# A change to a kernel

A Trainium2 kernel in raw Bass. Each change is traced through the code before it is run; then its result is given, and at the end why.

## The inputs

From the reference program:

~~~python
kernel_name = 'mk_vit_tower_cls_d1_tok_img768_r4_59e121'
~~~

The reference program's inputs, by name, type and shape:

~~~text
x: float32 [4, 3, 512, 192]
cls_tok: float32 [1, 1, 192]
L0_tok_freq_bands: float32 [6]
L0_tok_W: float32 [192, 6912]
L0_attn_norm1_w: float32 [192]
L0_attn_norm2_w: float32 [192]
L0_attn_wq: float32 [192, 512]
L0_attn_wk: float32 [192, 512]
L0_attn_wv: float32 [192, 192]
L0_attn_wo: float32 [192, 192]
L0_attn_bo: float32 [192]
L0_attn_u_param: float32 [8, 64]
L0_attn_v_param: float32 [8, 64]
L0_attn_w_pos: float32 [8, 64, 32]
L0_attn_w1: float32 [192, 384]
L0_attn_b1: float32 [384]
L0_attn_w2: float32 [384, 192]
L0_attn_b2: float32 [192]
L0_ffn_W1_w: float32 [192, 576]
L0_ffn_W1_b: float32 [576]
L0_ffn_W2_w: float32 [192, 192]
L0_ffn_W2_b: float32 [192]
L0_ffn_r_w: float32 [192, 8]
L0_ffn_r_b: float32 [8]
L0_ffn_fc_w: float32 [8, 192, 768]
L0_ffn_fc_b: float32 [8, 768]
L0_ffn_proj_w: float32 [8, 768, 192]
L0_ffn_proj_b: float32 [8, 192]
L0_ffn_ln1_w: float32 [192]
L0_ffn_ln1_b: float32 [192]
L0_ffn_ln2_w: float32 [192]
L0_ffn_ln2_b: float32 [192]
~~~

## The kernel

This version passes the check below. Parts that the changes do not touch are left out, as marked.

~~~python
from contextlib import ExitStack
import numpy as np
import concourse.bass as bass
from concourse import mybir
ALU = mybir.AluOpType
ACT = mybir.ActivationFunctionType
AX = mybir.AxisListType
F32 = mybir.dt.float32
F32R = mybir.dt.float32r
BF16 = mybir.dt.bfloat16
U32 = mybir.dt.uint32
B = 4
N = 512
L = N + 1
D = 192
DC = D // 2
BANDS = 6
XK = 3 * D
PADL = L + 1
HALF = PADL // 2
WINS = 2 * B
TOK = B * PADL
TILE = 103
TILES = [(t * TILE, min(TILE, L - t * TILE)) for t in range(5)]
NT = len(TILES)
# ... lines 26 to 29 left out
G4 = 4
# ... lines 31 to 36 left out
TWO_PI = 6.283185307179586
EPS = 1e-5
# ... lines 39 to 45 left out
def embed_phase(nc, s):
    NF = 3
    QW = [0, 4, 12, 28, 2 * NU]
    sem = s.sem
    x_in, w_in, const_in = [sem(f"x_in{c}") for c in range(5)], [sem(f"w_in{q}") for q in range(4)], sem("const_in")
    set_done, scaled, rounded_done, turn_done, aturn_done = (
        sem("set_done"), sem("scaled"), sem("rounded_done"), sem("turn_done"), sem("aturn_done"))
# ... lines 53 to 55 left out
    with ExitStack() as ctx:
        sb = lambda n, sh, dt=F32: ctx.enter_context(nc.sbuf_tensor(n, sh, dt))
# ... lines 58 to 68 left out
        sums = [s.bank[i] for i in range(4)]
        flip = [s.bank[4 + i] for i in range(2)]
        block = ctx.enter_context(nc.Block(no_gpsimd_drain=True))
        @block.sync
        def _(sp):
            sp.dma_start(freq[:, :], s.d["freq_cols"]).then_inc(const_in, 16)
            for c in range(5):
                sp.dma_start(x[:, c, 0, :], s.d["xT"][0, c]).then_inc(x_in[c], 16)
                if c < 4:
                    sp.dma_start(w[:, QW[c]:QW[c + 1], :],
                                 s.d["tok_wT"][QW[c]:QW[c + 1]].rearrange("k p n -> p k n")).then_inc(w_in[c], 16)
            sp.dma_start(s.ident[:, :], s.d["ident"]).then_inc(const_in, 16)
            sp.dma_start(cls_col[:, :], s.d["cls_cols"]).then_inc(const_in, 16)
            sp.wait_ge(zero_set, 1)
            for r in range(s.RING):
                sp.dma_start(s.shear[r, 0:TILE], zero[:, :]).then_inc(zeroed, 16)
            with sp.Fori(1, B) as b:
                for c in range(5):
                    sp.wait_ge(x_in[c], b * 16)
                    sp.dma_start(x[:, c, bass.ds(b, 1), :], s.d["xT"][bass.ds(b, 1), c].rearrange("b p n -> p b n")
                                 ).then_inc(x_in[c], 16)
            sp.wait_ge(zeroed, 16 * s.RING)
        @block.gpsimd
        def _(pool):
            pool.memset(zero[:, :], 0.0).then_inc(zero_set, 1)
        @block.vector
        def _(dve):
            dve.memset(half_pi[:, :], TWO_PI / 4).then_inc(set_done, 1)
            dve.memset(s.hT[:, :, :, L:PADL], 0.0).then_inc(set_done, 1)
            dve.wait_ge(const_in, 48)
            for b in range(B):
                dve.tensor_copy(s.hT[:, :, b, 0:1], cls_col[:, :].unsqueeze(2)).then_inc(set_done, 1)
            with dve.Fori(0, B) as b:
                for u, (c, f) in enumerate(UNITS):
# ... lines 103 to 107 left out
                    dve.tensor_scalar(n, xc, freq[:, u:u + 1], MAGIC, ALU.mult, ALU.add).then_inc(scaled, 1)
                    dve.wait_ge(scaled, b * NU + u + 1)
                    dve.tensor_scalar(n, n, MAGIC, None, ALU.subtract).then_inc(rounded_done, 1)
# ... lines 111 to 113 left out
                    dve.scalar_tensor_tensor(out=t, in0=xc, scalar=freq[:, u:u + 1], in1=n,
                                             op0=ALU.mult, op1=ALU.subtract).then_inc(turn_done, 1)
# ... lines 116 to 124 left out
                for c in range(2):
                    dve.wait_ge(flipped, b * 2 + c + 1)
                    dve.tensor_copy(s.hT[:, c, bass.ds(b, 1), 1:L], flip[c][0:DC, :].unsqueeze(1)).then_inc(embedded, 1)
        @block.scalar
        def _(act):
            act.wait_ge(set_done, 1)
            with act.Fori(0, B) as b:
                for u in range(NU):
                    act.wait_ge(turn_done, b * NU + u + 1)
                    act.wait_ge(feat_free, b * NU + u + 1)
                    act.activation(feat[:, u % NF, 0, :], turn[:, u % NF, :], ACT.Sin,
                                   scale=TWO_PI).then_inc(sin_done, 1)
                    act.wait_ge(aturn_done, b * NU + u + 1)
                    act.activation(feat[:, u % NF, 1, :], aturn[:, u % NF, :], ACT.Sin,
                                   bias=half_pi[:, :], scale=-TWO_PI).then_inc(cos_done, 1)
        @block.tensor
        def _(pe):
            pe.wait_ge(const_in, 48)
            pe.sem_inc(feat_free, NF)
            with pe.Fori(0, B) as b:
                for u in range(NU):
# ... lines 146 to 148 left out
                    for j, done in enumerate((sin_done, cos_done)):
                        pe.wait_ge(done, b * NU + u + 1)
# ... lines 151 to 156 left out
                    if u < NU - 1:
                        mm.then_inc(feat_free, 1)
                for c in range(2):
                    for m in range(4):
                        pe.wait_ge(tokens_done, b * 4 + m + 1)
                        mm = pe.transpose(flip[c][0:DC, 128 * m:128 * m + 128],
                                          tokens[:, m, DC * c:DC * c + DC], s.ident[:, :])
                    mm.then_inc(flipped, 1)
                pe.wait_ge(sums_done, b * 4 + 4)
                pe.sem_inc(feat_free, 1)
                pe.wait_ge(embedded, b * 2 + 2)
def win(t, w):
# ... lines 169 to 279 stand in the diff
    LAG = 4
    LATE = 3
    RT, MR, TT = 4, 5, LATE + 1
    SLOTS = G4 + 1
    SUMMING = range(G4 * NT + LATE, G4 * NT + LATE + NT)
    score_pair = lambda g: 0 if SUMMING[0] - 1 <= g <= SUMMING[-1] + 1 else g % 2
    last_in_pair = [max([e for e in range(g) if score_pair(e) == score_pair(g)], default=None) for g in range(NG)]
    slot = lambda h: h if h < SLOTS else h - SLOTS
    by_vector = lambda g: g >= AHEAD and g % 2 == 1
    vector_parts = lambda n: max(0, (n - AHEAD) // 2)
    scalar_parts = lambda n: n - vector_parts(n)
    RING = s.RING
    sem = lambda n: s.sem(f"a_{n}")
# ... lines 293 to 304 left out
    PRODS = [("p", 0), ("p", 1), ("q", 0), ("k", 0), ("v", (0, 1)), ("v", (2, 3)), ("v", (4,))] + [
# ... lines 306 to 314 left out
    first_parts = lambda n: sum({"v": 0, "p": 1}.get(kind, 2) for kind, _ in PRODS[:n])
    NHI = first_parts(NP)
    with ExitStack() as ctx:
        sb = lambda n, sh, dt=F32: ctx.enter_context(nc.sbuf_tensor(f"a_{n}", sh, dt))
# ... lines 319 to 324 left out
        h1 = sb("h1", [DC + 1, 2, PADL])
# ... lines 326 to 332 left out
        bias = sb("bias", [TILE, MR, PADL])
# ... lines 334 to 339 left out
        on = sb("on", [128, 2, PADL])
        pairs = [(s.bank[2 * i], s.bank[2 * i + 1]) for i in range(4)]
        psum2 = lambda i, rows=128: s.psum[0:rows, 2 * i:2 * i + 2, 0:HALF]
        halves = lambda ap: ap.rearrange("p (w n) -> p w n", w=2)
        block = ctx.enter_context(nc.Block(no_gpsimd_drain=True))
        @block.sync
        def _(sp):
            for dst, src in ((wqT, s.d["a_wqT"]), (wpos, s.d["a_wpos"]), (wv[:], s.d["a_wv"]), (wq[:], s.d["a_wq"]), (wk[:], s.d["a_wk"]),
                             (wo[:], s.d["a_wo"]), (bo[:], s.d["a_bo"]), (rest[0:3 * NPOS], s.d["a_table"])):
                sp.dma_start(dst, src).then_inc(const_in, 16)
            def stack(i, hg):
                sp.wait_ge(part3, i * 2 + hg + 1)
                for j in range(G4):
                    for part in range(3):
                        sp.dma_start(qpos[NPOS * part:NPOS * part + NPOS, hg * G4 + j, :],
                                     parts[NPOS * j:NPOS * j + NPOS, hg, part, :]).then_inc(stacked[hg], 16)
            def image(b, more):
                for g in range(NG + LAG):
# ... lines 358 to 369 left out
                    if g >= LAG:
# ... lines 371 to 378 left out
                        sp.dma_start(bias[0:r, h % MR, 0:L],
# ... lines 380 to 391 left out
        def _(pool):
            pool.memset(bias[:, :, L:PADL], -BIG).then_inc(pad_set, 1)
# ... lines 394 to 398 left out
            def third_part(i, p):
# ... lines 400 to 402 left out
                pool.tensor_tensor(parts[:, p, 2, :], rest[:, :], parts[:, p, 1, :], ALU.subtract).then_inc(part3, 1)
            def image(b, more):
                for g in range(NG):
# ... lines 406 to 408 left out
                    pool.tensor_scalar(row, row, inv[0:TILES[g % NT][1], g % TT:g % TT + 1], 1.0, ALU.mult,
                                       ALU.mult).then_inc(weighed, 1)
# ... lines 411 to 418 left out
        def _(pe):
# ... lines 420 to 426 left out
            def product(i, n, pair, between=lambda w: None, windows=(0, 1)):
                kind, p = PRODS[n]
                for w in windows:
                    out = pairs[pair][w]
                    for c in range(2):
                        rows = DC + c
                        if kind == "v":
                            if w < len(p):
                                i0, r = TILES[p[w]]
                                mm = pe.matmul(out[0:r, 0:H1 * VW], h1[0:rows, c, i0:i0 + r], wv[0:rows, c, :],
# ... lines 437 to 445 left out
            def image(b, more):
# ... lines 447 to 454 left out
                def position(g):
# ... lines 456 to 461 left out
                    if h % G4 == 0 and t == 0:
                        pe.wait_ge(stacked[h // G4], 16 * 3 * G4 * (b + 1))
# ... lines 464 to 495 left out
                def values(hg, w, jb, tiles, score_tile):
# ... lines 497 to 500 left out
                    rows = TILES[jb][1]
# ... lines 502 to 569 left out
        def _(act):
            def take(i, n, pair):
                kind, p = PRODS[n]
# ... lines 573 to 576 left out
                if kind == "p":
                    if not isinstance(i, int):
                        act.wait_ge(stacked[p], 16 * 3 * G4 * i)
# ... lines 580 to 583 left out
                for e in range(2):
                    dst = (q if kind == "q" else kh)[0:DK1, 2 * p + e, 0:PADL]
                    act.copy(halves(dst), whole[DK1 * e:DK1 * e + DK1]).then_inc(hi_done, 1)
            def repeat(i, n):
                kind, p = PRODS[n]
# ... lines 589 to 593 left out
            def image(b, more):
# ... lines 595 to 600 left out
                def put(g):
# ... lines 602 to 605 left out
                    src = s.psum[0:TILE, 6, 0:3 * TILE].rearrange("p (j n) -> p j n", j=3)[:, :, 0:r]
                    act.copy(probsT[:, slot(g // NT), 0:3, i0:i0 + r], src).then_inc(put_a, 1)
                def weigh(g):
                    i0, r = TILES[g % NT]
                    act.wait_ge(biased, b * NG + g + 1)
                    act.activation(scores[0:r, g % TT, 0:PADL], scores[0:r, g % TT, 0:PADL], ACT.Exp,
                                   bias=least[0:r, g % TT:g % TT + 1], scale=-1.0,
                                   accum_out=total[0:r, g % TT:g % TT + 1]).then_inc(exp_done, 1)
                def values_copy(hg, w):
                    act.wait_ge(values_done, b * 4 + hg * 2 + w + 1)
                    act.copy(on[:, hg, w * HALF:w * HALF + HALF], pairs[1][w][:, 0:HALF]).then_inc(values_out, 1)
# ... lines 617 to 651 left out
        def _(dve):
# ... lines 653 to 658 left out
            def load_image(i):
                dve.tensor_copy(h1[:, :, :], s.h1T[:, :, bass.ds(i, 1), :].rearrange("p c b n -> p c (b n)")).then_inc(image_in, 1)
            def take(i, n, pair):
                kind, p = PRODS[n]
# ... lines 663 to 696 left out
            def image(b, more):
# ... lines 698 to 714 left out
                def put(g):
# ... lines 716 to 719 left out
                    src = s.psum[0:TILE, 7, 0:2 * TILE].rearrange("p (j n) -> p j n", j=2)[:, :, 0:r]
                    dve.tensor_copy(probsT[:, slot(g // NT), 3:5, i0:i0 + r], src).then_inc(put_d, 1)
                def invert(g):
                    dve.wait_ge(exp_done, b * NG + g + 1)
                    rows = slice(0, TILES[g % NT][1])
                    dve.reciprocal(inv[rows, g % TT:g % TT + 1], total[rows, g % TT:g % TT + 1]).then_inc(total_inv, 1)
# ... lines 726 to 755 left out
def mlp_phase(nc, s):
    sem = lambda n: s.sem(f"m_{n}")
# ... lines 758 to 760 left out
    with ExitStack() as ctx:
        sb = lambda n, sh, dt=F32: ctx.enter_context(nc.sbuf_tensor(f"m_{n}", sh, dt))
        w1, w2, b2 = sb("w1", [DC + 1, 2, FF1]), sb("w2", [128, MC, D]), sb("b2", [DC, 2])
        hidden = sb("hidden", [128, 2, MC, HALF])
        block = ctx.enter_context(nc.Block(no_gpsimd_drain=True))
        @block.sync
        def _(sp):
            for dst, src in ((w1, s.d["m_w1"]), (w2, s.d["m_w2"]), (b2, s.d["m_b2"])):
                sp.dma_start(dst[:], src).then_inc(const_in, 16)
            sp.dma_start(s.hT[:, :, :, :], s.h_kept).then_inc(kept_in, 16)
# ... lines 771 to 797 left out
        def _(act):
            for w in range(WINS):
                for m in range(MC):
                    act.wait_ge(up_done, w * MC + m + 1)
                    if w >= 2:
                        act.wait_ge(down_done, 2 * (w - 1))
                    act.activation(hidden[:, w % 2, m, :], s.bank[3 * (w % 2) + m][:, 0:HALF], ACT.Gelu).then_inc(gelu_done, 1)
        @block.vector
        def _(dve):
            dve.wait_ge(const_in, 48)
            dve.wait_ge(kept_in, 16)
            for w in range(WINS):
                for c in range(2):
                    y, h = win(s.yT, w)[:, c, :], win(s.hT, w)[:, c, :]
                    dve.wait_ge(down_done, 2 * w + c + 1)
                    dve.scalar_tensor_tensor(out=y, in0=s.bank[6 + c][0:DC, 0:HALF], scalar=b2[:, c:c + 1], in1=y,
                                             op0=ALU.add, op1=ALU.add).then_inc(added, 1)
                    dve.wait_ge(added, 2 * w + c + 1)
                    dve.tensor_tensor(h, h, y, ALU.add).then_inc(summed, 1)
def channel_attention_phase(nc, s):
    sem = lambda n: s.sem(f"c_{n}")
    (const_in, set_done, image_in, qk_done, qk_out, gram_done, masked, exp_done, inverted, weighed, turned, turned_out,
     v_done, v_out, o_done, o_out, stored, loaded, flipped, flipped_out, out_done, added) = (
        sem("const_in"), sem("set_done"), sem("image_in"), sem("qk_done"), sem("qk_out"), sem("gram_done"),
        sem("masked"), sem("exp_done"), sem("inverted"), sem("weighed"), sem("turned"), sem("turned_out"),
# ... lines 823 to 826 left out
    with ExitStack() as ctx:
        sb = lambda n, sh, dt=F32: ctx.enter_context(nc.sbuf_tensor(f"c_{n}", sh, dt))
# ... lines 829 to 837 left out
        rows = sb("rows", [TILE, NT, D])
# ... lines 839 to 842 left out
        block = ctx.enter_context(nc.Block(no_gpsimd_drain=True))
        @block.sync
        def _(sp):
            for dst, src in ((w1, s.d["c_w1"]), (w2, s.d["c_w2"]), (b2, s.d["c_b2"]), (mask, s.d["c_mask"])):
                sp.dma_start(dst[:], src).then_inc(const_in, 16)
            with sp.Fori(0, B) as b:
                for c in range(2):
                    sp.wait_ge(o_out, b * 2 + c + 1)
                    to = scratch[bass.ds(b, 1), DC * L * c:DC * L * (c + 1)].rearrange("b (p n) -> (b p) n", n=L)
                    sp.dma_start(to, oT[:, c, 0:L]).then_inc(stored, 16)
            with sp.Fori(0, B) as b:
                sp.wait_ge(stored, 2 * 16 * B)
                for t, (i0, r) in enumerate(TILES):
                    sp.dma_start(rows[0:r, t, :], scratch[bass.ds(b, 1), D * i0:D * (i0 + r)].rearrange(
                        "b (p n) -> (b p) n", n=D)).then_inc(loaded, 16)
                sp.wait_ge(flipped, b * 2 + 2)
                stand_alone(sp, passed)
        @block.tensor
        def _(pe):
            pe.wait_ge(const_in, 64)
            with pe.Fori(0, B) as b:
# ... lines 864 to 884 left out
                for c in range(2):
                    pe.wait_ge(weighed, b * 2 + c + 1)
                    pe.transpose(s.bank[6 + c][0:DC, 0:DC], weights[:, c, :], s.ident[0:DC, 0:DC]).then_inc(turned, 1)
# ... lines 888 to 911 left out
        def _(act):
            with act.Fori(0, B) as b:
                for c in range(2):
                    act.wait_ge(v_done, b * 2 + c + 1)
                    act.copy(halves(vT[:, c, :]), psum2(1 + c, DC)).then_inc(v_out, 1)
                for c in range(2):
                    act.wait_ge(masked, b * 2 + c + 1)
                    act.activation(weights[:, c, :], weights[:, c, :], ACT.Exp, bias=least[:, c:c + 1], scale=-1.0,
                                   accum_out=total[:, c:c + 1]).then_inc(exp_done, 1)
                for c in range(2):
                    act.wait_ge(o_done, b * 2 + c + 1)
                    act.copy(halves(oT[:, c, :]), psum2(1 + c, DC)).then_inc(o_out, 1)
                act.wait_ge(stored, 2 * 16 * (b + 1))
        @block.vector
        def _(dve):
            dve.memset(z[DC:DC + 1, :, :], 1.0).then_inc(set_done, 1)
            dve.memset(o[:, :, L:PADL], 0.0).then_inc(set_done, 1)
            dve.wait_ge(const_in, 64)
            with dve.Fori(0, B) as b:
                dve.wait_ge(set_done, 2)
                dve.tensor_copy(z[0:DC, :, :], s.yT[:, :, bass.ds(b, 1), :].rearrange("p c b n -> p c (b n)")).then_inc(image_in, 1)
                for t, (i0, r) in enumerate(TILES):
                    dve.wait_ge(qk_done, b * NT + t + 1)
                    dve.tensor_copy(qk[0:r, t, :], s.bank[t % 2][0:r, 0:2 * D]).then_inc(qk_out, 1)
# ... lines 936 to 940 left out
                for c in range(2):
                    dve.wait_ge(exp_done, b * 2 + c + 1)
                    dve.reciprocal(inv[:, c:c + 1], total[:, c:c + 1]).then_inc(inverted, 1)
                    dve.wait_ge(inverted, b * 2 + c + 1)
                    dve.tensor_scalar(weights[:, c, :], weights[:, c, :], inv[:, c:c + 1], None, ALU.mult).then_inc(weighed, 1)
                for c in range(2):
                    dve.wait_ge(turned, b * 2 + c + 1)
                    dve.tensor_copy(weightsT[:, c, :], s.bank[6 + c][0:DC, 0:DC]).then_inc(turned_out, 1)
            with dve.Fori(0, B) as b:
                for c in range(2):
                    dve.wait_ge(flipped, b * 2 + c + 1)
                    dve.tensor_copy(o[:, c, 0:3 * TILE], s.bank[2 * c][0:DC, 0:3 * TILE])
                    dve.tensor_copy(o[:, c, 3 * TILE:L], s.bank[2 * c + 1][0:DC, 0:L - 3 * TILE]).then_inc(flipped_out, 1)
# ... lines 954 to 958 left out
def global_norm_phase(nc, s, tag, t, weight_cols, bias_cols):
    sem = lambda n: s.sem(f"{tag}_{n}")
    (const_in, set_done, summed, mean_done, mean_out, squared, var_done, root_done, scale_a, scale_b, shift_a, shift_b,
     normed) = (sem("const_in"), sem("set_done"), sem("summed"), sem("mean_done"), sem("mean_out"), sem("squared"),
                sem("var_done"), sem("root_done"), sem("scale_a"), sem("scale_b"), sem("shift_a"), sem("shift_b"),
                sem("normed"))
    COUNT = B * L * D
    with ExitStack() as ctx:
        sb = lambda n, sh, dt=F32: ctx.enter_context(nc.sbuf_tensor(f"{tag}_{n}", sh, dt))
        weight, bias = sb("weight", [DC, 2]), sb("bias", [DC, 2])
        mean_w, var_w, eps = sb("mean_w", [DC, DC]), sb("var_w", [DC, DC]), sb("eps", [DC, 1])
        sums, squares = sb("sums", [DC, B]), sb("squares", [DC, B])
        mean, neg_mean, rstd = sb("mean", [DC, 1]), sb("neg_mean", [DC, 1]), sb("rstd", [DC, 1])
        scale, shift = sb("scale", [DC, 2]), sb("shift", [DC, 2])
        sq = sb("sq", [DC, 2, B, L])
        m_ps, v_ps = s.bank[0][0:DC, 0:B], s.bank[1][0:DC, 0:B]
        block = ctx.enter_context(nc.Block(no_gpsimd_drain=True))
        @block.sync
        def _(sp):
            sp.dma_start(weight[:, :], weight_cols).then_inc(const_in, 16)
            sp.dma_start(bias[:, :], bias_cols).then_inc(const_in, 16)
        @block.tensor
        def _(pe):
            pe.wait_ge(set_done, 3)
            pe.wait_ge(summed, B)
            pe.matmul(m_ps, mean_w[:, :], sums[:, :], start=True, stop=True).then_inc(mean_done, 1)
            pe.wait_ge(squared, B)
            pe.matmul(v_ps, var_w[:, :], squares[:, :], start=True, stop=True).then_inc(var_done, 1)
        @block.vector
        def _(dve):
            dve.memset(mean_w[:, :], 1.0 / COUNT).then_inc(set_done, 1)
            dve.memset(var_w[:, :], 1.0 / (COUNT - 1)).then_inc(set_done, 1)
            dve.memset(eps[:, :], 1e-12).then_inc(set_done, 1)
            for b in range(B):
                dve.tensor_reduce(sums[:, b:b + 1], t[0:DC, :, b, 0:L], AX.XY, ALU.add).then_inc(summed, 1)
            dve.wait_ge(mean_done, 1)
            dve.tensor_reduce(mean[:, :], m_ps, AX.X, ALU.add).then_inc(mean_out, 1)
            dve.wait_ge(mean_out, 1)
            dve.tensor_scalar(neg_mean[:, :], mean[:, :], -1.0, None, ALU.mult).then_inc(mean_out, 1)
            dve.wait_ge(var_done, 1)
            dve.tensor_reduce(rstd[:, :], v_ps, AX.X, ALU.add).then_inc(mean_out, 1)
            dve.wait_ge(root_done, 1)
            dve.reciprocal(rstd[:, :], rstd[:, :]).then_inc(scale_a, 1)
            dve.wait_ge(scale_a, 1)
            dve.wait_ge(const_in, 32)
            dve.tensor_scalar(scale[:, :], weight[:, :], rstd[:, :], None, ALU.mult).then_inc(scale_b, 1)
            dve.wait_ge(scale_b, 1)
            dve.scalar_tensor_tensor(out=shift[:, :], in0=scale[:, :], scalar=neg_mean[:, :], in1=bias[:, :],
                                     op0=ALU.mult, op1=ALU.add).then_inc(shift_b, 1)
            dve.wait_ge(shift_b, 1)
            dve.tensor_scalar(t[0:DC, 1, :, :], t[0:DC, 1, :, :], scale[:, 1:2], shift[:, 1:2],
                              ALU.mult, ALU.add).then_inc(normed, 1)
        @block.scalar
        def _(act):
            act.wait_ge(mean_out, 2)
            for b in range(B):
                act.activation(sq[:, :, b, :], t[0:DC, :, b, 0:L], ACT.Square, bias=neg_mean[:, :],
                               accum_out=squares[:, b:b + 1]).then_inc(squared, 1)
            act.wait_ge(mean_out, 3)
            act.activation(rstd[:, :], rstd[:, :], ACT.Sqrt, bias=eps[:, :]).then_inc(root_done, 1)
            act.wait_ge(shift_b, 1)
            act.activation(t[0:DC, 0, :, :], t[0:DC, 0, :, :], ACT.Identity, bias=shift[:, 0:1],
                           scale=scale[:, 0:1]).then_inc(normed, 1)
def experts_phase(nc, s):
    sem = lambda n: s.sem(f"e_{n}")
    (const_in, set_done, summed, averaged, scores_done, scores_out, ranked, indexed, negated, exp_done, inverted,
     gated, spread, spread_out, index_in) = (
        sem("const_in"), sem("set_done"), sem("summed"), sem("averaged"), sem("scores_done"), sem("scores_out"),
        sem("ranked"), sem("indexed"), sem("negated"), sem("exp_done"), sem("inverted"), sem("gated"), sem("spread"),
# ... lines 1028 to 1032 left out
    with ExitStack() as ctx:
        sb = lambda n, sh, dt=F32: ctx.enter_context(nc.sbuf_tensor(f"e_{n}", sh, dt))
        rw, pick = sb("rw", [DC + 1, 2, EXPERTS]), sb("pick", [B, B, DC])
        mean = sb("mean", [DC + 1, 2, B])
# ... lines 1037 to 1048 left out
        psum2 = lambda i, n=128: s.psum[0:n, 2 * i:2 * i + 2, 0:HALF]
        halves = lambda ap: ap.rearrange("p (w n) -> p w n", w=2)
        block = ctx.enter_context(nc.Block(no_gpsimd_drain=True))
        @block.sync
        def _(sp):
            sp.dma_start(rw[:], s.d["e_rw"]).then_inc(const_in, 16)
            sp.dma_start(pick[:], s.d["e_pick"]).then_inc(const_in, 16)
            sp.wait_ge(indexed, 1)
            sp.dma_start(index_row.rearrange("a (p n) -> a p n", p=B), index[:, :]).then_inc(index_in, 16)
            sp.wait_ge(index_in, 16)
            with sp.Fori(0, B) as b:
                for k in range(TOPK):
                    e = sp.value_load(index_row[0:1, bass.ds(b * 8 + k, 1)], min_val=0, max_val=EXPERTS - 1)
                    sp.dma_start(fc[:, k], s.d["e_fc"][bass.ds(e, 1)].rearrange("e p c n -> (e p) c n")).then_inc(weights_in[k], 16)
                    sp.dma_start(proj[:, k], s.d["e_proj"][bass.ds(e, 1)].rearrange("e p c n -> (e p) c n")).then_inc(weights_in[k], 16)
                    sp.dma_start(pb[:, k], s.d["e_pb"][bass.ds(e, 1)].rearrange("e p c -> (e p) c")).then_inc(weights_in[k], 16)
                sp.wait_ge(added, (b + 1) * 2 * TOPK)
                stand_alone(sp, passed)
        @block.tensor
        def _(pe):
            pe.wait_ge(averaged, 1)
            pe.wait_ge(const_in, 32)
            pe.wait_ge(set_done, 2)
            for c in range(2):
                mm = pe.matmul(s.bank[0][0:B, 0:EXPERTS], mean[0:DC + c, c, :], rw[0:DC + c, c, :], start=c == 0, stop=c == 1)
            mm.then_inc(scores_done, 1)
            pe.wait_ge(gated, 1)
            for b in range(B):
                mm = pe.matmul(s.bank[1][0:DC, 8 * b:8 * b + 8], pick[:, b, :], gate[:, :], start=True, stop=True)
            mm.then_inc(spread, 1)
            pe.wait_ge(spread_out, 1)
            with pe.Fori(0, B) as b:
                pe.wait_ge(image_in, b + 1)
                for k in range(TOPK):
                    pe.wait_ge(weights_in[k], 48 * (b + 1))
                    for m in range(HC):
# ... lines 1085 to 1087 left out
                        for w in range(2):
                            for c in range(2):
                                mm = pe.matmul(s.bank[2 * (n % 2) + w][:, 0:HALF], fc[0:DC + c, k, c, 128 * m:128 * m + 128],
                                               x[0:DC + c, c, w * HALF:w * HALF + HALF], start=c == 0, stop=c == 1)
# ... lines 1092 to 1094 left out
                    for c in range(2):
                        for m in range(HC):
                            if c == 0:
                                pe.wait_ge(gelu_done, b * TOPK * HC + k * HC + m + 1)
                            for w in range(2):
                                mm = pe.matmul(s.bank[4 + 2 * c + w][0:DC, 0:HALF], proj[:, k, m, DC * c:DC * c + DC],
                                               hidden[:, k, m, w * HALF:w * HALF + HALF], start=m == 0, stop=m == HC - 1)
# ... lines 1102 to 1104 left out
        def _(act):
            act.wait_ge(negated, 1)
            act.activation(every[:, :], score[:, :], ACT.Exp, bias=neg[:, :], accum_out=total[:, :]).then_inc(exp_done, 1)
            act.activation(gate[:, :], top[:, :], ACT.Exp, bias=neg[:, :]).then_inc(exp_done, 1)
            with act.Fori(0, B) as b:
                for k in range(TOPK):
                    for m in range(HC):
                        n = k * HC + m
                        act.wait_ge(hidden_done, b * TOPK * HC + n + 1)
                        act.activation(halves(hidden[:, k, m, :]), psum2(n % 2), ACT.Gelu_apprx_tanh).then_inc(gelu_done, 1)
                act.wait_ge(out_done, (b + 1) * 2 * TOPK)
        @block.vector
        def _(dve):
            dve.memset(mean[DC:DC + 1, :, :], 1.0).then_inc(set_done, 1)
            dve.memset(x[DC:DC + 1, :, :], 1.0).then_inc(set_done, 1)
            dve.tensor_reduce(mean[0:DC, :, :], s.yT[:, :, :, 0:L], AX.X, ALU.add).then_inc(summed, 1)
            dve.wait_ge(summed, 1)
            dve.tensor_scalar(mean[0:DC, :, :], mean[0:DC, :, :], 1.0 / L, None, ALU.mult).then_inc(averaged, 1)
            dve.wait_ge(scores_done, 1)
            dve.tensor_copy(score[:, :], s.bank[0][0:B, 0:EXPERTS]).then_inc(scores_out, 1)
# ... lines 1125 to 1128 left out
            dve.tensor_scalar(neg[:, :], top[:, 0:1], -1.0, None, ALU.mult).then_inc(negated, 1)
            dve.wait_ge(exp_done, 2)
            dve.reciprocal(inv[:, :], total[:, :]).then_inc(inverted, 1)
            dve.wait_ge(inverted, 1)
            dve.tensor_scalar(gate[:, :], gate[:, :], inv[:, :], None, ALU.mult).then_inc(gated, 1)
            dve.wait_ge(spread, 1)
            dve.tensor_copy(gates[:, :, :], s.bank[1][0:DC, 0:8 * B].rearrange("p (b n) -> p b n", b=B)).then_inc(spread_out, 1)
            dve.wait_ge(spread_out, 1)
            dve.wait_ge(set_done, 2)
            with dve.Fori(0, B) as b:
                y = lambda c: s.yT[:, c, bass.ds(b, 1), :]
                g = lambda k: gates[:, bass.ds(b, 1), k:k + 1].rearrange("p b k -> p (b k)")
                dve.tensor_copy(x[0:DC, :, :], s.yT[:, :, bass.ds(b, 1), :].rearrange("p c b n -> p c (b n)")).then_inc(image_in, 1)
                for k in range(TOPK):
                    dve.wait_ge(weights_in[k], 48 * (b + 1))
                    dve.wait_ge(image_in, b + 1)
                    dve.tensor_scalar(pb[:, k, :], pb[:, k, :], g(k), None, ALU.mult).then_inc(biases, 1)
# ... lines 1146 to 1150 left out
                    for c in range(2):
# ... lines 1152 to 1154 left out
                        dve.scalar_tensor_tensor(out=yw, in0=psum2(2 + c, DC), scalar=g(k), in1=yw,
                                                 op0=ALU.mult, op1=ALU.add).then_inc(added, 1)
def output_phase(nc, s):
    sem = lambda n: s.sem(f"o_{n}")
    summed, flipped, copied = sem("summed"), sem("flipped"), sem("copied")
    ROWS = 4
    stored = [sem(f"stored{i}") for i in range(ROWS)]
    with ExitStack() as ctx:
        rows = ctx.enter_context(nc.sbuf_tensor("o_rows", [TILE, ROWS, D], F32))
        block = ctx.enter_context(nc.Block(no_gpsimd_drain=True))
        where = [(b, i0, r) for b in range(B) for i0, r in TILES]
        @block.vector
        def _(dve):
            for b in range(B):
                dve.tensor_tensor(s.yT[:, :, b, :], s.yT[:, :, b, :], s.hT[:, :, b, :], ALU.add).then_inc(summed, 1)
        @block.tensor
        def _(pe):
            for n, (b, i0, r) in enumerate(where):
                pe.wait_ge(summed, b + 1)
                if n >= 2:
                    pe.wait_ge(copied, n - 1)
                for c in range(2):
                    mm = pe.transpose(s.bank[n % 2][0:r, DC * c:DC * c + DC], s.yT[:, c, b, i0:i0 + r], s.ident[0:DC, 0:DC])
                mm.then_inc(flipped, 1)
        @block.scalar
        def _(act):
            for n, (b, i0, r) in enumerate(where):
                act.wait_ge(flipped, n + 1)
                if n >= ROWS:
                    act.wait_ge(stored[n % ROWS], 16 * (n // ROWS))
                act.copy(rows[0:r, n % ROWS, :], s.bank[n % 2][0:r, 0:D]).then_inc(copied, 1)
        @block.sync
        def _(sp):
            for n, (b, i0, r) in enumerate(where):
                sp.wait_ge(copied, n + 1)
# ... lines 1190 to 1196 stand in the diff
        sb = lambda n, sh, dt=F32: ctx.enter_context(nc.sbuf_tensor(n, sh, dt))
        in_use = []
        def semaphore(name):
            in_use.append(nc.alloc_semaphore(name=name))
            return in_use[-1]
        def free_semaphores():
            nc.clear_and_free_semaphores(in_use)
            in_use.clear()
            nc.all_engine_barrier()
        s.sem = semaphore
        s.psum = ctx.enter_context(nc.psum_tensor("psum", [128, 8, 512], F32))
        s.bank = [s.psum[:, i, :] for i in range(8)]
        s.ident = sb("ident", [128, 128])
        s.RING, s.PITCH = 20, 2 * L
        s.shear = nc.dram_tensor("shear", [s.RING, TILE + 1, s.PITCH], F32).ap()
        s.h_kept = nc.dram_tensor("h_kept", [DC, 2, B, PADL], F32).ap()
        s.lo_done = s.sem("lo_done")
        s.yT = sb("yT", [DC, 2, B, PADL])
# ... lines 1215 to 1232 stand in the diff
    half = NPOS // 2
    rate = np.exp(np.log(np.float32((L + 1) / 2)) / np.float32(half)).astype(np.float32)
    width = rate ** np.arange(1, half + 1, dtype=np.float32)
    assert REACH <= width[-1] < REACH + 1
    d = np.arange(-REACH, REACH + 1, dtype=np.float32)
    near = (np.abs(d)[None] <= width[:, None]).astype(np.float32)
    t = np.zeros((3, NPOS, PADL), np.float32)
    t[:, :half, :L] = near
    t[:, half:, :L] = near * np.sign(d)
    return t.reshape(3 * NPOS, PADL)
def layouts(i):
# ... lines 1244 to 1255 left out
    for u, (c, f) in enumerate(UNITS):
# ... lines 1257 to 1267 left out
    a["norm1_cols"] = cols("L0_attn_norm1_w")
# ... lines 1269 to 1283 left out
    wo = np.zeros((2, G4, VW, D), f32)
    wo[:, :, :DV1] = np.asarray(i["L0_attn_wo"]).reshape(2, G4, DV1, D)
# ... lines 1286 to 1288 left out
    a["norm2_cols"] = cols("L0_attn_norm2_w")
# ... lines 1290 to 1307 left out
def kernel(**inputs):
# ... lines 1309 to 1312 left out
    for name, a in layouts(inputs).items():
        arrays[f"in_{name}_dram"] = a
        d[name] = nc.dram_tensor(f"in_{name}_dram", a.shape, mybir.dt.from_np(a.dtype), kind="ExternalInput").ap()
    d["out"] = nc.dram_tensor("out_0_dram", (B, L, D), F32, kind="ExternalOutput").ap()
    program(nc, d)
    r = run_bass_kernel_spmd(nc, [arrays], core_ids=[0])
    return r.results[0]["out_0_dram"]
~~~

## The check

Each version is built for the chip and then run in the instruction-level simulator with its race detector on. The run must end, and the outputs must be finite and agree with the reference within bounds. A version can fail by a data race, a semaphore race, a deadlock, NaN or inf, wrong values, a read of memory that it has not written, or a refusal by the build. The simulator fills memory that was never written with NaN and refuses most reads of bytes that still belong to an earlier tile.

## Change 1, to the kernel above

~~~diff
--- before.py
+++ after.py
@@ -169,111 +169,129 @@
     return t[0:DC, :, w // 2, (w % 2) * HALF:(w % 2) * HALF + HALF]
 def both(ap):
     return ap.unsqueeze(1).broadcast_to([DC, 2, HALF])
-def layernorm_phase(nc, s, tag, src, dst):
+def norm_phase(nc, s, tag, src, center=True, scaled=None, weighted=None, weight_cols=None, spill=None):
     sem = lambda n: s.sem(f"{tag}_{n}")
-    mean_done, centered, squared, var_done, root_done, inverted, scaled, set_done = (
-        sem("mean_done"), sem("centered"), sem("squared"), sem("var_done"), sem("root_done"), sem("inverted"),
-        sem("scaled"), sem("set_done"))
+    (mean_set, mean_done, centered, squared, var_done, root_done, inverted, set_done, spread, weighted_done, scaled_done, weight_in,
+     spilled) = (
+        sem("mean_set"), sem("mean_done"), sem("centered"), sem("squared"), sem("var_done"), sem("root_done"),
+        sem("inverted"), sem("set_done"), sem("spread"), sem("weighted_done"), sem("scaled_done"), sem("weight_in"), sem("spilled"))
+    kinds = (["weighted"] if weighted is not None else []) + (["scaled"] if scaled is not None else [])
+    NK, NGR = len(kinds), WINS // G4
+    SPREAD = 4
     with ExitStack() as ctx:
         sb = lambda n, sh, dt=F32: ctx.enter_context(nc.sbuf_tensor(f"{tag}_{n}", sh, dt))
         sq = sb("sq", [DC, 2, B, PADL])
-        root = sb("root", [DC, WINS, HALF])
+        root = sb("root", [128, NGR, NK, HALF])
         mean_w = sb("mean_w", [DC, DC])
-        eps = sb("eps", [DC, 1])
+        one_hot = sb("one_hot", [128, G4, DC])
+        bias = sb("bias", [128, NK])
+        weight = sb("weight", [DC, 2])
+        c_of = scaled if scaled is not None and center else src
         mean = [s.bank[i][0:DC, 0:HALF] for i in range(2)]
-        var = [s.bank[2 + i][0:DC, 0:HALF] for i in range(2)]
+        var = [s.bank[2 + i][:, 0:HALF] for i in range(NGR)]
+        rows = [s.bank[4 + i][0:DC, 0:HALF] for i in range(SPREAD)]
+        order = [(G4 * gr + w, k) for gr in range(NGR) for w in range(G4) for k in range(NK)]
         block = ctx.enter_context(nc.Block(no_gpsimd_drain=True))
+        if weighted is not None or spill:
+            @block.sync
+            def _(sp):
+                if weighted is not None:
+                    sp.dma_start(weight[:, :], weight_cols).then_inc(weight_in, 16)
+                if spill:
+                    sp.dma_start(spill[0], spill[1]).then_inc(spilled, 16)
+                    sp.wait_ge(spilled, 16)
+        @block.gpsimd
+        def _(pool):
+            pool.memset(one_hot[:, :, :], 0.0).then_inc(set_done, 1)
+            for k in range(G4):
+                pool.wait_ge(set_done, k + 1)
+                pool.memset(one_hot[32 * k:32 * k + 1, k, :], 1.0).then_inc(set_done, 1)
+            for k, kind in enumerate(kinds):
+                pool.wait_ge(set_done, G4 + k + 1)
+                pool.memset(bias[:, k:k + 1], EPS * EPS if kind == "weighted" and scaled is not None else EPS).then_inc(set_done, 1)
+            if weighted is not None:
+                pool.wait_ge(set_done, G4 + NK + 1)
+                pool.memset(weighted[DC:DC + 1, :, :, :], 1.0).then_inc(set_done, 1)
+            pool.wait_ge(set_done, G4 + NK + 1 + (weighted is not None))
         @block.tensor
         def _(pe):
-            pe.wait_ge(set_done, 2)
-            for w in range(WINS):
-                if w >= 2:
-                    pe.wait_ge(centered, w - 1)
-                for c in range(2):
-                    mm = pe.matmul(mean[w % 2], mean_w[:, :], win(src, w)[:, c, :], start=c == 0, stop=c == 1)
-                mm.then_inc(mean_done, 1)
-            for w in range(WINS):
-                pe.wait_ge(squared, w + 1)
-                if w >= 2:
-                    pe.wait_ge(root_done, w - 1)
-                for c in range(2):
-                    mm = pe.matmul(var[w % 2], mean_w[:, :], win(sq, w)[:, c, :], start=c == 0, stop=c == 1)
+            def means(gr):
+                for w in range(G4 * gr, G4 * gr + G4):
+                    if w >= 2:
+                        pe.wait_ge(centered, w - 1)
+                    for c in range(2):
+                        mm = pe.matmul(mean[w % 2], mean_w[:, :], win(src, w)[:, c, :], start=c == 0, stop=c == 1)
+                    mm.then_inc(mean_done, 1)
+            def squares(gr):
+                pe.wait_ge(squared, G4 * gr + G4)
+                for c in range(2):
+                    for k in range(G4):
+                        mm = pe.matmul(var[gr][32 * k:32 * k + 32, :], mean_w[:, 0:32], win(sq, G4 * gr + k)[:, c, :],
+                                       start=c == 0, stop=c == 1, skip_group_check=True)
                 mm.then_inc(var_done, 1)
+            def hand_back(gr):
+                for n in range(G4 * NK * gr, G4 * NK * gr + G4 * NK):
+                    w, k = order[n]
+                    pe.wait_ge(inverted, gr * NK + k + 1)
+                    if n >= SPREAD:
+                        done = [order[m][1] for m in range(n - SPREAD + 1)]
+                        before = done[-1]
+                        pe.wait_ge(weighted_done if kinds[before] == "weighted" else scaled_done, done.count(before))
+                    pe.matmul(rows[n % SPREAD], one_hot[:, w % G4, :], root[:, gr, k, :], start=True,
+                              stop=True).then_inc(spread, 1)
+            pe.wait_ge(mean_set, 1)
+            for gr in range(NGR):
+                if center:
+                    means(gr)
+            for gr in range(NGR):
+                squares(gr)
+                if gr == 0:
+                    pe.wait_ge(set_done, 1 + G4)
+                if gr >= 1:
+                    hand_back(gr - 1)
+            hand_back(NGR - 1)
+        @block.scalar
+        def _(act):
+            for gr in range(NGR):
+                for w in range(G4 * gr, G4 * gr + G4):
+                    if center:
+                        act.wait_ge(centered, w + 1)
+                    act.activation(win(sq, w), win(c_of, w), ACT.Square).then_inc(squared, 1)
+                act.wait_ge(set_done, 1 + G4 + NK)
+                act.wait_ge(var_done, gr + 1)
+                for k, kind in enumerate(kinds):
+                    act.activation(root[:, gr, k, :], var[gr], ACT.Sqrt, bias=bias[:, k:k + 1],
+                                   scale=1.0 + EPS if kind == "weighted" and scaled is not None else 1.0).then_inc(root_done, 1)
         @block.vector
         def _(dve):
-            dve.memset(mean_w[:, :], 1.0 / D).then_inc(set_done, 1)
-            dve.memset(eps[:, :], EPS).then_inc(set_done, 1)
-            for w in range(WINS):
-                dve.wait_ge(mean_done, w + 1)
-                dve.tensor_tensor(win(dst, w), win(src, w), both(mean[w % 2]), ALU.subtract).then_inc(centered, 1)
-            for w in range(WINS):
-                dve.wait_ge(root_done, w + 1)
-                dve.reciprocal(root[:, w, :], root[:, w, :]).then_inc(inverted, 1)
-                dve.wait_ge(inverted, w + 1)
-                dve.tensor_tensor(win(dst, w), win(dst, w), both(root[:, w, :]), ALU.mult).then_inc(scaled, 1)
-        @block.scalar
-        def _(act):
-            for w in range(WINS):
-                act.wait_ge(centered, w + 1)
-                act.activation(win(sq, w), win(dst, w), ACT.Square).then_inc(squared, 1)
-            act.wait_ge(set_done, 2)
-            for w in range(WINS):
-                act.wait_ge(var_done, w + 1)
-                act.activation(root[:, w, :], var[w % 2], ACT.Sqrt, bias=eps[:, :]).then_inc(root_done, 1)
-def rmsnorm_phase(nc, s, tag, src, weight_cols, dst, spill=None):
-    sem = lambda n: s.sem(f"{tag}_{n}")
-    squared, ms_done, root_done, inverted, set_done, weight_in, scaled, spilled = (
-        sem("squared"), sem("ms_done"), sem("root_done"), sem("inverted"), sem("set_done"), sem("weight_in"),
-        sem("scaled"), sem("spilled"))
-    with ExitStack() as ctx:
-        sb = lambda n, sh, dt=F32: ctx.enter_context(nc.sbuf_tensor(f"{tag}_{n}", sh, dt))
-        sq = sb("sq", [DC, 2, B, PADL])
-        root = sb("root", [DC, WINS, HALF])
-        mean_w = sb("mean_w", [DC, DC])
-        eps = sb("eps", [DC, 1])
-        weight = sb("weight", [DC, 2])
-        ms = [s.bank[i][0:DC, 0:HALF] for i in range(2)]
-        block = ctx.enter_context(nc.Block(no_gpsimd_drain=True))
-        @block.sync
-        def _(sp):
-            sp.dma_start(weight[:, :], weight_cols).then_inc(weight_in, 16)
-            if spill:
-                sp.dma_start(spill[0], spill[1]).then_inc(spilled, 16)
-                sp.wait_ge(spilled, 16)
-        @block.gpsimd
-        def _(pool):
-            pool.memset(dst[DC:DC + 1, :, :, :], 1.0).then_inc(set_done, 1)
-        @block.tensor
-        def _(pe):
-            pe.wait_ge(set_done, 3)
-            for w in range(WINS):
-                pe.wait_ge(squared, w + 1)
-                if w >= 2:
-                    pe.wait_ge(root_done, w - 1)
-                for c in range(2):
-                    mm = pe.matmul(ms[w % 2], mean_w[:, :], win(sq, w)[:, c, :], start=c == 0, stop=c == 1)
-                mm.then_inc(ms_done, 1)
-        @block.vector
-        def _(dve):
-            dve.memset(mean_w[:, :], 1.0 / D).then_inc(set_done, 1)
-            dve.memset(eps[:, :], EPS).then_inc(set_done, 1)
-            dve.wait_ge(weight_in, 16)
-            for w in range(WINS):
-                dve.wait_ge(root_done, w + 1)
-                dve.reciprocal(root[:, w, :], root[:, w, :]).then_inc(inverted, 1)
-                dve.wait_ge(inverted, w + 1)
-                for c in range(2):
-                    dve.scalar_tensor_tensor(out=win(dst, w)[:, c, :], in0=win(src, w)[:, c, :],
-                                             scalar=weight[:, c:c + 1], in1=root[:, w, :],
-                                             op0=ALU.mult, op1=ALU.mult).then_inc(scaled, 1)
-        @block.scalar
-        def _(act):
-            for w in range(WINS):
-                act.activation(win(sq, w), win(src, w), ACT.Square).then_inc(squared, 1)
-            act.wait_ge(set_done, 3)
-            for w in range(WINS):
-                act.wait_ge(ms_done, w + 1)
-                act.activation(root[:, w, :], ms[w % 2], ACT.Sqrt, bias=eps[:, :]).then_inc(root_done, 1)
+            def invert(gr):
+                for k in range(NK):
+                    dve.wait_ge(root_done, gr * NK + k + 1)
+                    dve.reciprocal(root[:, gr, k, :], root[:, gr, k, :]).then_inc(inverted, 1)
+            dve.memset(mean_w[:, :], 1.0 / D).then_inc(mean_set, 1)
+            if center:
+                for w in range(WINS):
+                    dve.wait_ge(mean_done, w + 1)
+                    dve.tensor_tensor(win(c_of, w), win(src, w), both(mean[w % 2]), ALU.subtract).then_inc(centered, 1)
+            invert(0)
+            if weighted is not None:
+                dve.wait_ge(weight_in, 16)
+            for n, (w, k) in enumerate(order):
+                if n == G4 * NK // 2:
+                    invert(1)
+                dve.wait_ge(spread, n + 1)
+                if kinds[k] == "weighted":
+                    for c in range(2):
+                        out = dve.scalar_tensor_tensor(out=win(weighted, w)[:, c, :], in0=win(c_of, w)[:, c, :],
+                                                       scalar=weight[:, c:c + 1], in1=rows[n % SPREAD],
+                                                       op0=ALU.mult, op1=ALU.mult)
+                    out.then_inc(weighted_done, 1)
+                else:
+                    if center:
+                        dve.wait_ge(squared, w + 1)
+                    if weighted is not None:
+                        dve.wait_ge(weighted_done, w + 1)
+                    dve.tensor_tensor(win(scaled, w), win(c_of, w), both(rows[n % SPREAD]), ALU.mult).then_inc(scaled_done, 1)
 def attention_phase(nc, s):
     NG = H1 * NT
     AHEAD = 10
@@ -1190,7 +1208,7 @@
                 sp.dma_start(s.out[b, i0:i0 + r, :], rows[0:r, n % ROWS, :]).then_inc(stored[n % ROWS], 16)
             for i in range(ROWS):
                 sp.wait_ge(stored[i], 16 * (len(where) // ROWS))
-def program(nc, d):
+def program(nc, d, upto=99, dump=None):
     with ExitStack() as ctx:
         s = Shared()
         s.d, s.out = d, d["out"]
@@ -1215,18 +1233,28 @@
         s.h1T = ctx.enter_context(nc.sbuf_tensor("h1T", [DC + 1, 2, B, PADL], F32))
         with nc.sbuf_tensor("hT", [DC, 2, B, PADL], F32) as s.hT:
             embed_phase(nc, s)
-            layernorm_phase(nc, s, "n1", s.hT, s.yT)
-            rmsnorm_phase(nc, s, "n2", s.yT, s.d["norm1_cols"], s.h1T, (s.h_kept, s.hT[:, :, :, :]))
+            if dump: dump(nc, "h", s.hT[:, :, :, :], [DC, 2, B, PADL])
+            norm_phase(nc, s, "n1", s.hT, scaled=s.yT, weighted=s.h1T, weight_cols=s.d["norm1_cols"],
+                       spill=(s.h_kept, s.hT[:, :, :, :]))
+            if dump: dump(nc, "y", s.yT[:, :, :, :], [DC, 2, B, PADL])
+            if dump: dump(nc, "h1", s.h1T[0:DC, :, :, :], [DC, 2, B, PADL])
+        if upto < 2: return
         attention_phase(nc, s)
         free_semaphores()
-        rmsnorm_phase(nc, s, "n3", s.yT, s.d["norm2_cols"], s.h1T)
+        if dump: dump(nc, "x2", s.yT[:, :, :, :], [DC, 2, B, PADL])
+        if upto < 3: return
+        norm_phase(nc, s, "n3", s.yT, center=False, weighted=s.h1T, weight_cols=s.d["norm2_cols"])
         s.hT = ctx.enter_context(nc.sbuf_tensor("h_again", [DC, 2, B, PADL], F32))
         mlp_phase(nc, s)
-        layernorm_phase(nc, s, "n4", s.hT, s.yT)
+        if dump: dump(nc, "hp", s.hT[:, :, :, :], [DC, 2, B, PADL])
+        norm_phase(nc, s, "n4", s.hT, scaled=s.yT)
         channel_attention_phase(nc, s)
         free_semaphores()
+        if dump: dump(nc, "u", s.yT[:, :, :, :], [DC, 2, B, PADL])
         global_norm_phase(nc, s, "g1", s.yT, s.d["ln1_w_cols"], s.d["ln1_b_cols"])
+        if dump: dump(nc, "x5", s.yT[:, :, :, :], [DC, 2, B, PADL])
         experts_phase(nc, s)
+        if dump: dump(nc, "u6", s.yT[:, :, :, :], [DC, 2, B, PADL])
         global_norm_phase(nc, s, "g2", s.yT, s.d["ln2_w_cols"], s.d["ln2_b_cols"])
         output_phase(nc, s)
 def position_table():
~~~

### Trace

1. The diff in order.
 - `layernorm_phase` and `rmsnorm_phase` become one `norm_phase`. Its buffers are `sq`, `root` [128, 2, NK, 257], `mean_w`, `one_hot` [128, 4, 96], `bias` and `weight`. It uses banks 0-1 (mean), 2-3 (var) and 4-7 (rows), with 13 semaphores.
 - The sync block carries the weight load and the spill.
 - The gpsimd block carries the memsets of `one_hot`, `bias` and the ones row of `weighted`, counted on `set_done`.
 - The tensor block has `means`, `squares` and `hand_back`. The scalar block squares and takes roots. The vector block centres, inverts and scales.
 - `program` gains `upto` and `dump`. n1+n2 become one call, and n3 and n4 use the new function.

2. Algebra for n1. With v = mean(c²), the layernorm output is y = c/sqrt(v+E), and mean(y²) = v/(v+E). The RMS norm of y is then c/sqrt(v(1+E)+E²). The code has `scale=1.0 + EPS` and bias `EPS * EPS` for the weighted kind, and scale 1.0 with bias EPS for the scaled kind. For n3 `scaled` is None, so scale is 1.0 and bias EPS; n4 has kind scaled only, with the same values. All three match the removed formulas.

3. `set_done` counts. The pool's zero memset gives 1. Row writes at partitions 0, 32, 64, 96 wait for 1, 2, 3, 4 and give 2 to 5. Bias columns wait for 5 (and 6) and give 5+NK. The ones row of `weighted` waits for 5+NK. Each increment is held behind the previous one, so every value has one meaning. PE waits for `1 + G4` = 5, with all `one_hot` writes landed; ACT waits for 5+NK, with both bias columns landed. The overlap of the zero fill with the row writes is ordered by the wait for 1. `mean_w` has its own `mean_set`, and PE waits for 1.

4. Means. Windows 0 and 1 go to banks 0 and 1. Window 2 waits `centered` ≥ 1, so window 0's read of bank 0 is over; window 7 waits for 6, which covers window 5 in bank 1. DVE waits `mean_done` w+1 and writes yT from hT. PE reads only hT, so centring into yT touches nothing that PE reads.

5. Squares. For gr = 0 PE waits `squared` ≥ 4. The output is `var[gr][32 * k:32 * k + 32, :]` with stationary `mean_w[:, 0:32]` (96 by 32) and moving 96 by 257. The order is c=0 for k=0..3 with `start`, then c=1 for k=0..3. Question: does k=1's start clear k=0's bits before c=1 accumulates? The Trainium skill's PSUM page says a zero region on this chip is the bank times the quadrants written, and that groups in different quadrants of one bank are independent. Each output is exactly one quadrant, so all four groups survive. All operands start at SBUF partition 0, so no two row tiles share the bank. Output starts 0/32/64/96 are the column tiles the tensor engine page allows.

6. Only the last of eight matmuls increments `var_done`. The tensor engine page says matmuls start and complete in program order, so `var_done` 1 covers all quadrants. ACT then reads bank 2 over 128 partitions by 257 columns, all written. PE meanwhile may write bank 3, a different bank. Each var bank is written once per phase, so there is no reuse to guard.

7. `hand_back` values. Partitions 32k..32k+31 of `root[:, gr, j, :]` hold window 4gr+k. `one_hot[:, w % 4, :]` has ones in partition 32(w%4) only, so the output is that window's reciprocal on 96 rows. Question: can a non-finite value in one window's column spoil the others, since 0 times NaN is NaN? The suspect column is 256, the pad in odd windows and token 256 in even ones. For n1, `s.hT[:, :, :, L:PADL]` is memset to 0, so v = 0 and the reciprocals are 1e5 and about 316, finite; yT's pad becomes 0. For n3 the attention's pad writes are left out. The removed code squared and used the same full windows in a run that had to be free of NaN and inf, so those bytes were finite. For n4 the pad is hT's kept 0 plus an MLP output, which comes from finite operands. Mean squares are non-negative and the bias is positive, so no root is zero.

8. Bank reuse in `rows`, NK=2. n=4 reuses bank 4: `done` is order[0..0], kind weighted, count 1, so it waits `weighted_done` ≥ 1. n=5: scaled, count 1. n=15: done covers 0..11, last kind scaled, count 6, which is item 11, the previous user of bank 7. For NK=1, n=4 waits for count 1 and n=7 for 4. Each wait names the consumer of item n-4. The first of the two `scalar_tensor_tensor` reads carries no increment, but it precedes the second on VectorE's strict FIFO queue and its read of the bank is over when the second finishes, as the vector page's pipeline flush between ops describes.

9. Could the engines wait in a cycle? DVE centres all eight windows, needing only PE's means and its own increments. ACT squares 0..3, then waits `var_done` 1; PE gives it after `squared` 4. ACT roots group 0, squares 4..7, waits `var_done` 2; PE gives it before `hand_back(0)`. DVE `invert(0)` needs `root_done` NK, which is already reachable. PE's n=0 needs `inverted` 1. At n=4 DVE enters `invert(1)`, needing `root_done` 4, and PE has already issued `squares(1)`. PE's n=8 needs `inverted` 3, given there. PE's n=8 also needs `weighted_done` 3 from DVE n=4, which follows `invert(1)`. For NK=1, `invert(1)` comes at n=2 and PE's n=4 needs `inverted` 2 and item 0. With `center=False`, ACT squares yT at once and no `centered` wait remains. No cycle forms.

10. In-place update of yT in n1. The scaled item overwrites window w, which ACT squared and the weighted item read. The lines `dve.wait_ge(squared, w + 1)` and `dve.wait_ge(weighted_done, w + 1)` stand before it, and the order puts weighted first. DVE's read of its own centred data follows `spread`, which follows PE's wait on `squared`, which follows ACT's wait on `centered`. In n3 nothing writes yT, since the output is h1T.

11. In-place reciprocal. ACT writes root, DVE waits `root_done`, PE waits `inverted`; groups never share a slice. DVE waits `weight_in` 16 before reading `weight`.

12. Spill. It now reads hT while PE and DVE read hT; nobody writes it in n1. `sp.wait_ge(spilled, 16)` closes the block before hT's memory is released, and `mlp_phase` loads from `h_kept` later.

13. Operands and space. Each vector instruction has one PSUM input. Pool touches SBUF only. `root` shrinks from 8224 to 4112 bytes per partition and `one_hot` adds 1536, so the phase's own use falls. Semaphores go from 16 to 13 before the first release, and from 16 to 26 for n3 plus n4, beside a few tens of others. `upto=99` and `dump=None` leave the new returns and dumps inert.

14. Weighing. No fault was met. The riskiest new access is the four interleaved accumulation groups in one var bank, closed by the exact quadrant slices `[32 * k:32 * k + 32, :]`. Next is the in-place overwrite of yT, closed by the `squared` and `weighted_done` waits. The forecast is a pass, with a small remainder for builder rules on the quadrant outputs.

Verdict before the run: it passes the check (chance of passing: 88 in 100).

### Result

The version passed the check.

## Why change 1 passed

A near version failed with a data race:

~~~text
RaceCondition: Serialization hazard (Pool instruction with Q7 core 0 writing SBUF partitions 32-47 then Pool instruction with Q7 core 2 writing SBUF partitions 32-47): the earlier instruction is Pool instruction #9 and engine Pool is only synchronized with Pool instructions through #7 when the current instruction issues; two Q7 cores both reading, or both writing, the same 16 SBUF partitions at the same time can corrupt data and hang the Pool engine (seen on trn2 hardware). Make the Pool engine wait for the earlier instruction's completion before it issues the current one.
Earlier instruction:
[cut]
~~~

From that version to this one (the hunks that bear on the fault; 5 others are left out):

~~~diff
--- before.py
+++ after.py
@@ -203,13 +203,15 @@
         @block.gpsimd
         def _(pool):
-            pool.memset(mean_w[:, :], 1.0 / D).then_inc(set_done, 1)
             pool.memset(one_hot[:, :, :], 0.0).then_inc(set_done, 1)
-            pool.wait_ge(set_done, 2)
             for k in range(G4):
+                pool.wait_ge(set_done, k + 1)
                 pool.memset(one_hot[32 * k:32 * k + 1, k, :], 1.0).then_inc(set_done, 1)
             for k, kind in enumerate(kinds):
+                pool.wait_ge(set_done, G4 + k + 1)
                 pool.memset(bias[:, k:k + 1], EPS * EPS if kind == "weighted" and scaled is not None else EPS).then_inc(set_done, 1)
             if weighted is not None:
+                pool.wait_ge(set_done, G4 + NK + 1)
                 pool.memset(weighted[DC:DC + 1, :, :, :], 1.0).then_inc(set_done, 1)
+            pool.wait_ge(set_done, G4 + NK + 1 + (weighted is not None))
         @block.tensor
         def _(pe):
~~~

The fragile place is the Pool queue. A message fact decides it: two Q7 cores must not write the same 16 partitions at once, whatever bytes they write, and cores count from the operand's start partition. The Trainium skill's GPSIMD page adds that consecutive Pool instructions are no barrier between cores.

`pool.memset(one_hot[32 * k:32 * k + 1, k, :], 1.0)` at k=1 starts at partition 32, so core 0 serves 32-47. `bias[:, k:k + 1]` starts at 0 over 128 partitions, so core 2 serves 32-47. The near version waits only for `set_done` 2, before the rows. Synchronised through #7 therefore fits the zero fill, #8 the k=0 row, and #9 the k=1 row. The later instruction is very likely the first `bias` memset; the message does not name it. The tensors differ, so no shared byte is needed.

Here `pool.wait_ge(set_done, G4 + k + 1)` holds that memset until 5, one fill plus four rows. `k + 1` keeps the rows behind the fill. `G4 + NK + 1` keeps the ones row of `weighted`, where core 0 serves 96-111, behind the `bias` columns, where core 6 does. The last wait keeps later phases' Pool work behind it, since the block has `no_gpsimd_drain=True`. Removing any one of these waits alone is not run. The simulator's pass does not settle the chip.

The trace in hindsight. The forecast was right. Step 3 decided it: its counts 1, 2 to 5 and 5+NK recount correctly, and it saw each Pool memset held behind the previous one. It gave only the byte overlap of fill and rows as a reason, and missed the core overlap between different tensors. Step 14 ranked other accesses as riskiest.

Step 4, "PE reads only hT", is false: those matmuls also read `mean_w`. Step 13, "Each vector instruction has one PSUM input", is false: `reciprocal` and `memset` have none, and the others have one. Step 6, "PE meanwhile may write bank 3", is false too: `squares(1)` waits for `squared` 8, and ACT issues the squares of windows 4 to 7 only after the group 0 roots that read bank 2. Step 7 leaves a term out of n4's pad: `mlp_phase` adds yT's own pad into `y` before `h` takes `y`, so that pad also rests on the attention's left-out lines. Step 7 on n3's pad and step 13's "a few tens of others" rested on left-out lines. The pass settles, for the simulator, the four-quadrant groups, the finite pads and the absence of a cycle.

To carry over. When Pool memsets with different start partitions follow each other, work out for each which Q7 core serves which 16 partitions, counting from the operand's start, and check for a completion wait wherever two cores meet on one block, even in different tensors.
